# A change to a kernel

A Trainium2 kernel in Tile for eight cores. Each change is traced through the code before it is run; then its result is given, and at the end why.

## The inputs

From the reference program:

~~~python
kernel_name = 'mk_adaln_d1_jaxref_r8_3658cc'
_drawn_inputs = setup_float32
def setup_float32(seed: int=0):
    np.random.seed(seed)
    _w = jnp.asarray
    def _L0_attn_setup():
        import jax, jax.numpy as jnp
        import numpy as np
        N_HEAD = 16
        EPS = 1e-06
        def _linear_attention(q, k, v):
            B, H, D = (q.shape[1], q.shape[2], q.shape[3])
            def step(carry, qkv_t):
                S, z = carry
                qt, kt, vt = qkv_t
                S = S + kt[..., :, None] * vt[..., None, :]
                z = z + kt
                num = jnp.einsum('bhi,bhij->bhj', qt, S)
                den = jnp.sum(qt * z, axis=-1, keepdims=True)
                return ((S, z), num / (den + EPS))
            S0 = jnp.zeros((B, H, D, D), q.dtype)
            z0 = jnp.zeros((B, H, D), q.dtype)
            _, y = jax.lax.scan(step, (S0, z0), (q, k, v))
            return y
        key = jax.random.key(0)
        k1, k2, k3 = jax.random.split(key, 3)
        B, T, C = (2, 256, 128)
        x = jax.random.normal(k1, (B, T, C), dtype=jnp.float32)
        w_attn = jax.random.normal(k2, (C, 3 * C), dtype=jnp.float32) * 0.02
        w_proj = jax.random.normal(k3, (C, C), dtype=jnp.float32) * 0.02
        return {'x': x, 'w_attn': w_attn, 'w_proj': w_proj}
    _L0_attn_in = _L0_attn_setup()
    def _L0_ffn_setup():
        import jax, jax.numpy as jnp
        import numpy as np
        D = 128
        H = 512
        E = 8
        B, N = (2, 256)
        key = jax.random.key(0)
        ks = jax.random.split(key, 5)
        x = jax.random.normal(ks[0], (B, N, D), dtype=jnp.float32)
        W1 = jax.random.normal(ks[1], (E, D, H), dtype=jnp.float32) / np.sqrt(D)
        W2 = jax.random.normal(ks[2], (E, H, D), dtype=jnp.float32) / np.sqrt(H)
        Wg = jax.random.normal(ks[3], (D, E), dtype=jnp.float32) / np.sqrt(D)
        bg = jax.random.normal(ks[4], (E,), dtype=jnp.float32) * 0.01
        return {'x': x, 'W1': W1, 'W2': W2, 'Wg': Wg, 'bg': bg}
    _L0_ffn_in = _L0_ffn_setup()
    _L0_c = _w((lambda *s: np.random.randn(*s).astype(np.float32) * 0.05)(2, 128))
    _L0_wmod = _w((lambda *s: np.random.randn(*s).astype(np.float32) * 0.05)(128, 6 * 128) * 128 ** (-0.5))
    _d = {'L0_attn_x': _L0_attn_in['x'], 'L0_attn_w_attn': _L0_attn_in['w_attn'], 'L0_attn_w_proj': _L0_attn_in['w_proj'], 'L0_ffn_W1': _L0_ffn_in['W1'], 'L0_ffn_W2': _L0_ffn_in['W2'], 'L0_ffn_Wg': _L0_ffn_in['Wg'], 'L0_ffn_bg': _L0_ffn_in['bg'], 'L0_c': _L0_c, 'L0_wmod': _L0_wmod}
    _x0 = _d['L0_attn_x']
    _d['L0_attn_x'] = jax.random.normal(jax.random.fold_in(jax.random.key(0), 1), (2, 2048, 128), dtype=_x0.dtype)
    del _x0
    return _d
def setup_float32(seed=0):
    import zlib
    import numpy as np
    out = dict(_drawn_inputs(seed))
    spreads = {}
    factors = {'L0_attn_w_attn': 8.0, 'L0_attn_w_proj': 8.0, 'L0_ffn_bg': 3.051}
    for name, (base, spread) in spreads.items():
        noise = np.random.default_rng([zlib.crc32(name.encode()), seed]).standard_normal(out[name].shape)
        drawn = base * np.exp(spread * noise) if base else spread * noise
        out[name] = jnp.asarray(drawn.astype(out[name].dtype))
    for name, factor in factors.items():
        out[name] = (out[name] * factor).astype(out[name].dtype)
    return out
def setup_inputs():
    return {k: jnp.asarray(v).astype(jnp.bfloat16) for k, v in setup_float32(0).items()}
~~~

## The kernel

This version passes the check below. Lines that stand in the diff are not repeated here, as marked.

~~~python
import ml_dtypes
import numpy as np
from concourse import bass, mybir
from concourse.libnrt import (
    PhysicalAddress,
    get_dma_mask_from_physical,
    logical_to_physical_core_id,
)
BF = mybir.dt.bfloat16
F32 = mybir.dt.float32
F16 = mybir.dt.float16
U16 = mybir.dt.uint16
ACT = mybir.ActivationFunctionType
OP = mybir.AluOpType
AX = mybir.AxisListType
NC = 4
NE = 8
CAP = 64
STRIDE = 256
EARLYMOD = True
WARM0, WARM2, WARM3 = 9, 9, 3
def input_shard_spec():
    return {
        "L0_attn_x": ("core_a", ("core_b", "hbm"), None),
        "L0_c": ("core_a", None),
    }
def _constants():
    p = np.arange(128)
    cols = {}
# ... lines 30 to 38 stand in the diff
        offs[k] = (at, v.shape[1])
        at += v.shape[1]
        parts.append(np.asarray(v, np.float32))
    packed = np.concatenate(parts, axis=1).astype(ml_dtypes.bfloat16)
    f32 = np.concatenate(
        [
            (p[:, None] // 8 % 4 == np.arange(4)[None, :]).astype(np.float32),
            p[:, None] % CAP
            + float(STRIDE) * (2 * np.arange(4)[None, :] + p[:, None] // CAP),
        ],
        axis=1,
    ).astype(np.float32)
    iota = np.broadcast_to(
        (STRIDE * np.arange(8)[:, None] + np.arange(CAP)[None, :]).reshape(1, -1),
        (128, 8 * CAP),
    ).astype(np.uint16)
    r = np.arange(8)
    prev = ((r[:, None] // 4 == r[None, :] // 4) & (r[None, :] < r[:, None])).astype(
        np.float32
    )
    return packed, offs, f32, np.ascontiguousarray(iota), prev
def kernel(tc, ins, outs):
    nc = tc.nc
    out = outs[0]
    packed, offs, f32c, iotac, prevc = _constants()
    nconst = packed.shape[1]
    d_const = nc.inline_tensor(packed, name="k_packed")
    d_f32 = nc.inline_tensor(f32c, name="k_f32")
    d_iota = nc.inline_tensor(iotac, name="k_iota")
    d_prev = nc.inline_tensor(prevc, name="k_prev")
    V, S, P, T, Y = nc.vector, nc.scalar, nc.gpsimd, nc.tensor, nc.sync
    ET = mybir.EngineType
    def act_table(i):
        S.add_instruction(
            mybir.InstLoadActFuncSet(
                name=nc.get_next_instruction_name(),
                act_func_set_id=i,
                engine=ET.Activation,
                ins=[],
                outs=[],
            )
        )
    with (
        tc.sbuf_pool(name="sb", bufs=1) as sb,
        tc.psum_pool(name="ps", bufs=1) as ps,
        tc.manual_schedule(engines={ET.PE, ET.Activation, ET.DVE, ET.Pool}),
# ... lines 85 to 91 stand in the diff
        x_sb = sb.tile([128, NC, 128], BF, name="x_sb")
        Y.dma_start(x_sb[:], ins["L0_attn_x"][0].rearrange("(c p) d -> p c d", p=128))
        act_table(6)
        c_col = sb.tile([128, 1], BF, name="c_col")
        S.dma_start(c_col[:], ins["L0_c"][0].unsqueeze(1))
        wmod = sb.tile([128, 768], BF, name="wmod")
        Y.dma_start(wmod[:], ins["L0_wmod"][:, :])
        K = sb.tile([128, nconst + 384], BF, name="K")
        S.dma_start(K[:, 0:nconst], d_const[:, :])
        w_proj = sb.tile([128, 128], BF, name="w_proj")
        Y.dma_start(w_proj[:], ins["L0_attn_w_proj"][:, :])
        w_attn = sb.tile([128, 384], BF, name="w_attn")
# ... lines 104 to 111 stand in the diff
        Y.dma_start(bg[:], ins["L0_ffn_bg"][:].unsqueeze(0))
        pid = Y.partition_id()
        prev = sb.tile([128, 8], F32, name="prev")
        Y.dma_start(prev[:], d_prev[bass.ds(pid, 1), :].to_broadcast([128, 8]))
        iota = sb.tile([128, NE * CAP], U16, name="iota")
        Y.dma_start(iota[:], d_iota[:, :])
        w1 = sb.tile([128, NE, 512], BF, name="w1")
        w2 = sb.tile([128, NE, 4, 128], BF, name="w2")
        for h in range(2):
            es = slice(4 * h, 4 * h + 4)
            Y.dma_start(w1[:, es], ins["L0_ffn_W1"][es].rearrange("e d h -> d e h"))
        for h in range(2):
            es = slice(4 * h, 4 * h + 4)
            Y.dma_start(
                w2[:, es], ins["L0_ffn_W2"][es].rearrange("e (p k) d -> p e k d", k=4)
            )
# ... lines 128 to 134 stand in the diff
        ones384 = K[:, nconst : nconst + 384]
        headmask, slotid = kf[:, 0:4], kf[:, 4:8]
        eps = sb.tile([128, 8], F32, name="eps")
        V.memset(ones384, 1.0)
        V.memset(eps[:, 2:8], 0.0)
        V.memset(eps[:, 4:8:2], 1.0)
        V.memset(eps[:, 2:3], 1.0)
        V.memset(eps[:, 0:1], 1e-5)
        V.memset(eps[:, 1:2], 1e-6)
        pay = sb.tile([128, 16], F32, name="pay")
        V.memset(pay[:], 0.0)
        vm = sb.tile([128, 16, 160], BF, name="vm")
        P.memset(vm[:], 0.0)
        onesf = sb.tile([128, 128], F32, name="onesf")
        P.memset(onesf[:], 1.0)
        ident16 = sb.tile([128, 128], F16, name="ident16")
        def warm(n, tile):
            for _ in range(n):
                mm(tile[:, 0:384], ones128, ones384, True, True)
        idle = pa([128, 512], tag="num", name="idle")
        warm(WARM0, idle)
        sil = sb.tile([128, 1], BF, name="sil")
        t0 = sb.tile([128, 1], F32, name="t0")
        t1 = sb.tile([128, 1], F32, name="t1")
        t2 = sb.tile([128, 1], F32, name="t2")
        st1 = sb.tile([128, NC, 6], F32, name="st1")
        mv1 = [sb.tile([128, 2, 2], F32, name=f"mv1{h}") for h in range(2)]
        r1 = [sb.tile([128, 2], F32, name=f"r1{h}") for h in range(2)]
        for h in range(2):
            for c in range(2):
                V.bn_stats(st1[:, 2 * h + c, :], x_sb[:, 2 * h + c, :])
            for c in range(2):
                V.bn_aggr(mv1[h][:, c, :], st1[:, 2 * h + c, :])
        def rstd(r, mv, step):
            if step == 0:
                S.activation(r[:], mv[:, :, 1], ACT.Ln, bias=eps[:, 0:1])
            else:
                S.activation(r[:], r[:], ACT.Exp, scale=-0.5)
        S.activation(t0[:], c_col[:], ACT.Exp, scale=-1.0)
        S.activation(t1[:], t0[:], ACT.Ln, bias=eps[:, 2:3])
        rstd(r1[0], mv1[0], 0)
        S.activation(t2[:], t1[:], ACT.Exp, scale=-1.0)
        rstd(r1[0], mv1[0], 1)
        S.activation(sil[:], c_col[:], ACT.Identity, scale=t2[:])
        rstd(r1[1], mv1[1], 0)
        rstd(r1[1], mv1[1], 1)
        xT = sb.tile([128, 512], BF, name="xT")
        xtp = pa([128, 512], BF, tag="num", name="xtp")
        for c in range(NC):
            T.transpose(xtp[:, c * 128 : c * 128 + 128], x_sb[:, c], ident)
        mps = pa([128, 136], name="mps")
        for n, k in enumerate((0, 1, 3, 4, 2)):
            mm(mps[:, n : n + 1], wmod[:, k * 128 : k * 128 + 128], sil[:], n == 0, n == 4)
        mm(mps[:, 8:136], sil[:].to_broadcast([128, 128]), wmod[:, 640:768], False, True)
        mod = sb.tile([128, 5], F32, name="mod")
        sa, ca1, sbm, cb1, ga0 = (mod[:, i : i + 1] for i in range(5))
        gsb = sb.tile([128, 128], F32, name="gsb")
        xn = sb.tile([128, NC, 128], BF, name="xn")
        tp = [pa([128, 256], BF, name="tp") for _ in range(2)]
        hT = [sb.tile([128, 256], BF, name=f"hT{h}") for h in range(2)]
        for c in range(NC):
            V.tensor_scalar(
                xn[:, c],
                x_sb[:, c],
                mv1[c // 2][:, c % 2, 0:1],
                r1[c // 2][:, c % 2 : c % 2 + 1],
                OP.subtract,
                OP.mult,
            )
            if c == 1:
                V.tensor_tensor(mod[:], mps[:, 0:5], eps[:, 3:8], OP.add)
            T.transpose(tp[c // 2][:, c % 2 * 128 : c % 2 * 128 + 128], xn[:, c], ident)
        S.activation(hT[0][:], tp[0][:], ACT.Identity, bias=sa, scale=ca1)
        V.tensor_scalar(hT[1][:], tp[1][:], ca1, sa, OP.mult, OP.add)
        S.activation(xT[:], xtp[:], ACT.Copy)
        S.activation(gsb[:], mps[:, 8:136], ACT.Copy)
        ga = sb.tile([128, 2], F32, name="ga")
        g = sb.tile([128, 128], F32, name="g")
        gs = sb.tile([128, 128], F32, name="gs")
        P.tensor_scalar(ga[:, 0:1], ga0, 0.0, 2.0, OP.is_ge, OP.mult)
        P.tensor_scalar(ga[:, 0:1], ga[:, 0:1], -1.0, None, OP.add)
        P.tensor_tensor(ga[:, 1:2], ga[:, 0:1], ga0, OP.mult)
        P.tensor_scalar(ga[:, 1:2], ga[:, 1:2], 0.25, None, OP.max)
        P.tensor_tensor(ga[:, 1:2], ga[:, 0:1], ga[:, 1:2], OP.mult)
        wgf = sb.tile([128, 8], F32, name="wgf")
        bgf = sb.tile([1, 8], F32, name="bgf")
        wgp = sb.tile([128, 8], F32, name="wgp")
        sbf = sb.tile([128, 128], F32, name="sbf")
        P.tensor_copy(sbf[:], sbm.to_broadcast([128, 128]))
        P.tensor_copy(wgf[:], wg[:])
        P.tensor_copy(bgf[:], bg[:])
        P.tensor_scalar(wgp[:], wgf[:], cb1, None, OP.mult)
        P.tensor_copy(ident16[:], ident)
        kq = [pa([128, 2, 256], name="kq") for _ in range(2)]
        vtp = pa([128, 4, 128], tag="num", name="vtp")
        wt = pa([128, 128], BF, name="wt")
        wpgT = sb.tile([128, 128], BF, name="wpgT")
        for h in range(2):
            mm(kq[h][:, 0], w_attn[:, 128:256], hT[h][:], True, True)
            mm(kq[h][:, 1], w_attn[:, 0:128], hT[h][:], True, True)
        for h in range(2):
# ... lines 236 to 241 stand in the diff
        qm = [sb.tile([128, 2, 4, 128], BF, name=f"qm{h}") for h in range(2)]
        fkt = sb.tile([128, 4, 128], BF, name="fkt")
# ... lines 244 to 249 stand in the diff
            for j in js:
                o = qm[h][:, :, j, :]
                i = fkq[h][:, 1].rearrange("p (c t) -> p c t", c=2)
                if on_act:
                    S.activation(o, i, ACT.Copy, scale=headmask[:, j : j + 1])
                else:
                    V.tensor_scalar(o, i, headmask[:, j : j + 1], None, OP.mult)
        S.activation(ekq[0][:], kq[0][:], ACT.Exp)
# ... lines 258 to 263 stand in the diff
        qmask(0, (3,), True)
        V.scalar_tensor_tensor(fkq[1][:], kq[1][:], 0.0, ekq[1][:], OP.max, OP.add)
# ... lines 266 to 352 stand in the diff
        sbd = sb.tile([128, 128], BF, name="sbd")
        zbd = sb.tile([128, 128], BF, name="zbd")
        every = sb.tile([128, 8, 16], F32, name="every")
        cct = tc.collective(
            replica_groups=[list(range(8))], shared_outs=[every[:]], sems=1
        )
        with cct as cc:
# ... lines 360 to 398 stand in the diff
        )
        V.reduce_sum(sprev[:], wev[:].rearrange("p r f -> p f r"), axis=AX.X)
        V.tensor_scalar(zbd[:], block, sprev[:, 8:9], None, OP.mult)
        V.tensor_tensor(
            sbd[:].rearrange("p (h j) -> p h j", j=8),
            block.rearrange("p (h j) -> p h j", j=8),
# ... lines 405 to 440 stand in the diff
        nmr = [sb.tile([128, 2], F32, name=f"nmr{h}") for h in range(2)]
# ... lines 442 to 452 stand in the diff
            for c in range(2):
                V.bn_stats(st2[:, 2 * h + c, :], x1c(2 * h + c))
            for c in range(2):
                V.bn_aggr(mv2[h][:, c, :], st2[:, 2 * h + c, :])
            rstd(r2[h], mv2[h], 0)
            rstd(r2[h], mv2[h], 1)
        def b8(t):
            return t[:].unsqueeze(2).to_broadcast([128, 2, 8])
        def e8(t):
            return t.unsqueeze(1).to_broadcast([128, 2, 8])
        def pair(shape, dt, name):
            return [sb.tile(shape, dt, name=f"{name}{h}") for h in range(2)]
        la, lb, lc, ld = (pair([128, 2, 8], F32, f"lo{i}") for i in range(4))
        mx, my = (pair([128, 2], F32, f"mx{i}") for i in range(2))
        oh = pair([128, 2, 8], BF, "oh")
        pr = pair([128, 2, 8], F32, "pr")
        pos = pair([128, 2], F32, "pos")
        p16 = pair([128, 2], F16, "p16")
        H = range(2)
        for h in H:
            V.tensor_tensor(la[h][:], lg[h][:], b8(r2[h]), OP.mult)
        for h in H:
            V.tensor_tensor(lb[h][:], la[h][:], e8(gconst), OP.add)
            V.scalar_tensor_tensor(nmr[h][:], mv2[h][:, :, 0], -1.0, r2[h][:], OP.mult, OP.mult)
            for c in range(2):
                S.activation(
                    xn2[:, 2 * h + c],
                    x1c(2 * h + c),
                    ACT.Identity,
                    bias=nmr[h][:, c : c + 1],
                    scale=r2[h][:, c : c + 1],
                )
        act_table(11)
        for h in H:
            V.reduce_max(mx[h][:], lb[h][:], axis=AX.X)
        for h in H:
            V.tensor_tensor(lc[h][:], lb[h][:], b8(mx[h]), OP.is_ge)
        for h in H:
            V.tensor_tensor(ld[h][:], lc[h][:], e8(w8), OP.mult)
        for h in H:
            V.reduce_max(my[h][:], ld[h][:], axis=AX.X)
        rk = []
        for h in H:
            V.tensor_tensor(oh[h][:], ld[h][:], b8(my[h]), OP.is_equal)
            t = pa([128, 2, 8], name="rk")
            mm(t[:], ident, e8(base), True, False)
            mm(t[:], strict, oh[h][:], False, False)
            mm(t[:, 1], ones128, oh[h][:, 0], False, True)
            rk.append(t)
        for h in H:
            V.tensor_tensor(pr[h][:], rk[h][:], oh[h][:], OP.mult)
        for h in H:
            V.reduce_sum(pos[h][:], pr[h][:], axis=AX.X)
        cnt = pa([128, 2, 8], name="cnt")
        for h in H:
            for c in range(2):
                mm(cnt[:, h], ones128, oh[h][:, c], h + c == 0, h + c == 2)
        cint = sb.tile([1, 1], mybir.dt.int32, name="cint")
        warm(WARM3, idle2)
        W = NE * CAP
        pt = sb.tile([128, NC, W], BF, name="pt")
        hs = [[sb.tile([128, 256], BF, name=f"hs{h}{q}") for q in range(2)] for h in H]
        posr = pair([128, 256], F16, "posr")
        pu = sb.tile([128, 2, 4, 256], BF, name="pu")
        ge = sb.tile([128, 2, 4, 2, 4, CAP], BF, name="ge")
        ys = sb.tile([128, 2, 4, 128], BF, name="ys")
        w1v = w1[:].rearrange("p e (h k) -> p e k h", k=4)
        hg = []
        for h in H:
            t = [pa([128, 256], name="hg") for _ in range(2)]
            for c in (2 * h, 2 * h + 1):
                V.tensor_scalar(pt[:, c], iota[:], pos[h][:, c % 2 : c % 2 + 1], None, OP.is_equal)
                for q in range(2):
                    mm(t[q][:], xn2[:, c], pt[:, c, 256 * q : 256 * q + 256], c % 2 == 0, c % 2 == 1)
            if h == 0:
                V.tensor_reduce(cint[:], cnt[0:1], axis=AX.XY, op=OP.max)
            hg.append(t)
        def modulate(h, q, on_act):
            o, i = hs[h][q][:], hg[h][q][:]
            if on_act:
                S.activation(o, i, ACT.Identity, bias=sbm, scale=cb1)
            else:
                V.tensor_scalar(o, i, cb1, sbm, OP.mult, OP.add)
        def up(h, k2, src=None, dst=None):
            src = src or hs
            wp = pa([128, 2, 4, CAP], name="wp")
            for i in range(2):
                e = 2 * k2 + i
                for k in range(4):
                    mm(
                        wp[:, i, k],
                        w1v[:, e, k],
                        src[h][e // 4][:, e % 4 * CAP : e % 4 * CAP + CAP],
                        i + k == 0,
                        i + k == 4,
                    )
            S.activation(ge[:, h, k2] if dst is None else dst, wp[:], ACT.Gelu_apprx_tanh)
        def down(h, k2, src=None, dst=None, yp=None):
            src = ge[:, h, k2] if src is None else src
            if yp is None:
                yp = pa([128, 128], name="yp")
            for k in range(4):
                for i in range(2):
                    mm(
                        yp[64 * i : 64 * i + 64, :],
                        src[:, i, k],
                        w2[:, 2 * k2 + i, k],
                        k == 0,
                        k == 3,
                        tile_position=(0, 64 * i),
                    )
            V.tensor_tensor(ys[:, h, k2] if dst is None else dst, yp[:], g[:], OP.mult)
        def unsort(h, k2, sel=None, src=None):
            sel = pu[:, h, k2] if sel is None else sel
            src = ys[:, h, k2] if src is None else src
            for c in range(2):
                mm(x1[h][:, c], sel[:, c * 128 : c * 128 + 128], src, False, k2 == 3)
        def rows(h, t=None):
            if t is None:
                t = pa([128, 256], name="prow")
            for c in range(2):
                mm(
                    t[:, c * 128 : c * 128 + 128],
                    p16[h][:, c : c + 1].to_broadcast([128, 128]),
                    ident16[:],
                    c == 0,
                    c == 1,
                )
            V.tensor_copy(posr[h][:], t[:])
        def slots(h, k2):
            V.tensor_scalar(pu[:, h, k2], posr[h][:], slotid[:, k2 : k2 + 1], None, OP.is_equal)
        hd = sb.tile([128, 512], BF, name="hd")
        hm = sb.tile([128, 512], BF, name="hm")
        gd = sb.tile([128, 2, 512], BF, name="gd")
        rd = sb.tile([128, 512], BF, name="rd")
        gdiag = sb.tile([128, 128], BF, name="gdiag")
        def overflow(wp, acc):
            for h in H:
                V.tensor_copy(p16[h][:], pos[h][:])
                rows(h, wp[h][:, 0:256])
            for c in range(NC):
                mm(acc[:, 128 * c : 128 * c + 128], xn2[:, c], ident, c == 0, c == 3)
            V.tensor_scalar(hd[:], acc[:], cb1, sbm, OP.mult, OP.add)
            V.tensor_tensor(gdiag[:], ident, g[:], OP.mult)
            for e in range(NE):
                for h in H:
                    o = hm[:, 256 * h : 256 * h + 256]
                    V.scalar_tensor_tensor(
                        o, posr[h][:], float(STRIDE * e + CAP), hd[:, 256 * h : 256 * h + 256], OP.is_ge, OP.mult
                    )
                    V.scalar_tensor_tensor(o, posr[h][:], float(STRIDE * (e + 1)), o, OP.is_lt, OP.mult)
                for k in range(4):
                    mm(wp[k % 2][:], w1v[:, e, k], hm[:], True, True)
                    S.activation(gd[:, k % 2], wp[k % 2][:], ACT.Gelu_apprx_tanh)
                    mm(acc[:], w2[:, e, k], gd[:, k % 2], e + k == 0, e == NE - 1 and k == 3)
# ... lines 608 to 614 stand in the diff
        for h in H:
            P.memset(near[h][:], 0.0)
            P.memset(far[h][:], 0.0)
# ... lines 618 to 624 stand in the diff
            skip_runtime_bounds_check_because="a count of at most STRIDE tokens",
        )
        with tc.If(most > CAP):
            overflow(spare[:2], spare[2])
        if not EARLYMOD:
            modulate(0, 0, True)
            modulate(0, 1, False)
        up(0, 0)
        up(0, 1)
        modulate(1, 0, False)
        modulate(1, 1, False)
        for h in H:
            V.tensor_copy(p16[h][:], pos[h][:])
        rows(0)
        rows(1)
        slots(0, 0)
        slots(0, 1)
        seq = [(h, k2) for h in H for k2 in range(4)]
        for n in range(0, 8, 2):
            if n + 2 < 8:
                up(*seq[n + 2])
                up(*seq[n + 3])
            if n >= 2:
                unsort(*seq[n - 2])
                unsort(*seq[n - 1])
            if n == 4:
                V.tensor_copy(ob[0][:], x1[0][:])
            down(*seq[n])
            down(*seq[n + 1])
            if n + 2 < 8:
                slots(*seq[n + 2])
                slots(*seq[n + 3])
# ... lines 657 to 664 stand in the diff
        ) as cc:
            for arm in tc.SwitchCoreId([mybir.EngineType.Pool], n=512):
                rank = arm.logical % 8
                dst = logical_to_physical_core_id(arm.logical - rank, arm.node_id_4)
                me = int(arm) % 128
                def count(ranks):
                    return sum(
                        bin(
                            get_dma_mask_from_physical(
                                logical_to_physical_core_id(
                                    arm.logical + k, arm.node_id_4
                                ),
                                me,
                            )
                        ).count("1")
                        for k in ranks
                    )
                if rank == 0:
                    cc.wait_entry_barrier(synchronizes=lands)
                    for h in H:
                        cc.wait_inc(cc.sems[2 * h], count(range(1, 4)), acquire=[near[h][:]])
                        cc.wait_inc(cc.sems[2 * h + 1], count(range(4, 8)), acquire=[far[h][:]])
                else:
                    pad = PhysicalAddress.from_phys(dst, node_id=arm.node_id_4)
                    for h in H:
                        cc.remote_dma(
                            near[h][:, rank - 1] if rank < 4 else far[h][:, rank - 4],
                            ob[h][:],
                            remote_sem=cc.sems[2 * h + (rank >= 4)],
                            pid=pad.pnc,
                            routing_id=pad.rid,
# ... lines 696 to 700 stand in the diff
~~~

## The check

Each version is built for the chip and then run in the instruction-level simulator with its race detector on. The run must end, and the outputs must be finite and agree with the reference within bounds. A version can fail by a data race, a semaphore race, a deadlock, NaN or inf, wrong values, a read of memory that it has not written, or a refusal by the build. The simulator fills memory that was never written with NaN and refuses most reads of bytes that still belong to an earlier tile. Tile gives a tile its slot at its first write; tiles of one tag take their slots in the order in which the code first writes them, while other ready work may be reordered; a deadlock over slots is found when the kernel is built.

## Change 1, to the kernel above

~~~diff
--- before.py
+++ after.py
@@ -30,9 +30,10 @@
     cols["ident"] = np.eye(128)
     cols["block"] = (p[:, None] // 8 == p[None, :] // 8).astype(np.float32)
     cols["strict"] = (p[:, None] < p[None, :]).astype(np.float32)
-    cols["neg"] = np.where(p[:, None] > p[None, :], -3.0e38, 0.0)
+    cols["neg"] = np.where(p[:, None] % 64 > np.arange(64)[None, :], -3.0e38, 0.0)
     cols["w8"] = np.broadcast_to(8.0 - np.arange(8), (128, 8))
     cols["base"] = np.broadcast_to(float(STRIDE) * np.arange(8), (128, 8))
+    cols["tri64"] = (p[:, None] % 64 <= np.arange(64)[None, :]).astype(np.float32)
     cols["tri"] = (p[:, None] <= p[None, :]).astype(np.float32)
     offs, parts, at = {}, [], 0
     for k, v in cols.items():
@@ -85,7 +86,7 @@
     ):
         def pa(shape, dt=F32, tag="s", name=None):
             return ps.tile(
-                shape, dt, tag=tag, bufs={"s": 7, "num": 1}[tag], name=name or tag
+                shape, dt, tag=tag, bufs={"s": 6, "num": 2}[tag], name=name or tag
             )
         def mm(o, lhsT, rhs, start, stop, **kw):
             T.matmul(o, lhsT=lhsT, rhs=rhs, start=start, stop=stop, skip_group_check=True, **kw)
@@ -104,8 +105,8 @@
         Y.dma_start(w_attn[:], ins["L0_attn_w_attn"][:, :])
         kf = sb.tile([128, 8], F32, name="kf")
         Y.dma_start(kf[:], d_f32[:, :])
-        xr = sb.tile([128, NC, 128], BF, name="xr")
-        Y.dma_start(xr[:], ins["L0_attn_x"][0].rearrange("(p c) d -> p c d", c=NC))
+        xr = sb.tile([128, 2, 256], BF, name="xr")
+        Y.dma_start(xr[:], ins["L0_attn_x"][0].rearrange("(h p c) d -> p h c d", h=2, c=2).rearrange("p h c d -> p h (c d)"))
         wg = sb.tile([128, 8], BF, name="wg")
         Y.dma_start(wg[:], ins["L0_ffn_Wg"][:, :])
         bg = sb.tile([1, 8], BF, name="bg")
@@ -128,7 +129,7 @@
         def const(name):
             a, n = offs[name]
             return K[:, a : a + n]
-        ident, tri, strict = const("ident"), const("tri"), const("strict")
+        ident, tri, strict = const("ident"), const("tri64"), const("strict")
         block, neg, w8, base = const("block"), const("neg"), const("w8"), const("base")
         triones = K[:, nconst - 128 : nconst + 384]
         ones128 = K[:, nconst : nconst + 128]
@@ -236,6 +237,10 @@
             for c in range(2):
                 mm(vtp[:, 2 * h + c], hT[h][:, c * 128 : c * 128 + 128], w_attn[:, 256:384], h + c == 0, h + c == 2)
         T.transpose(wt[:], w_proj[:], ident)
+        wgc = sb.tile([128, 8], F32, name="wgc")
+        whl = sb.tile([128, 2, 8], BF, name="whl")
+        wph = sb.tile([128, 2, 8], BF, name="wph")
+        wpg = sb.tile([128, 128], BF, name="wpg")
         ekq = [sb.tile([128, 2, 256], BF, name=f"ekq{h}") for h in range(2)]
         nkq = sb.tile([128, 2, 256], F32, name="nkq")
         fkq = [sb.tile([128, 2, 256], BF, name=f"fkq{h}") for h in range(2)]
@@ -244,6 +249,7 @@
         vdiag = vm[:].rearrange("p b (j s) -> p b j s", s=40)[:, :, :, 0:8]
         gpsb = sb.tile([128, 24], F32, name="gpsb")
         gconst = gpsb[:, 8:16]
+        fq = [fkq[h][:, 1].rearrange("p (c i t) -> p c i t", c=2, i=2) for h in range(2)]
         def fk(c):
             return fkq[c // 2][:, 0, c % 2 * 128 : c % 2 * 128 + 128]
         def qmask(h, js, on_act=False):
@@ -258,6 +264,12 @@
         S.activation(nkq[:], kq[1][:], ACT.Relu, scale=-1.0)
         S.activation(wpgT[:], wt[:], ACT.Identity, scale=ga[:, 1:2])
         S.activation(ekq[1][:], nkq[:], ACT.Exp, scale=-1.0)
+        gps = pa([128, 16], name="gps")
+        mm(gps[:, 0:8], onesf[:], wgp[:], True, True)
+        mm(gps[:, 8:16], sbf[:], wgf[:], False, False)
+        mm(gps[:, 8:16], onesf[0:1, :], bgf[:], False, True)
+        wp2 = pa([128, 128], BF, name="wp2")
+        T.transpose(wp2[:], wpgT[:], ident)
         V.tensor_scalar(ekq[0][:], ekq[0][:], 1.0, None, OP.min)
         V.scalar_tensor_tensor(fkq[0][:], kq[0][:], 0.0, ekq[0][:], OP.max, OP.add)
         qmask(0, range(3))
@@ -266,87 +278,91 @@
         S.activation(
             vdiag, vtp[:].rearrange("p c (g j d) -> p (c g) j d", g=4, j=4), ACT.Copy
         )
-        A = [sb.tile([128, 4, 512], BF, name=f"A{c}") for c in range(NC)]
-        def mask(c):
-            sc = [pa([128, 512], name="sc") for _ in range(4)]
-            for gr in range(4):
-                if plan[c][gr] == "A":
+        S.activation(gpsb[:, 0:16], gps[:], ACT.Copy)
+        S.activation(wpg[:], wp2[:], ACT.Copy)
+        P.tensor_scalar(wgc[:], gpsb[:, 0:8], -1.0 / 128, None, OP.mult)
+        P.tensor_tensor(wgc[:], wgc[:], wgp[:], OP.add)
+        P.tensor_copy(whl[:, 0], wgc[:])
+        P.tensor_tensor(whl[:, 1], wgc[:], whl[:, 0], OP.subtract)
+        A = [sb.tile([128, 4, 2, 4, 64], BF, name=f"A{h}") for h in range(2)]
+        plan = ["AAAV", "AAAV"]
+        def scores(h, grs):
+            sc = {gr: pa([128, 2, 4, 64], name="sc") for gr in grs}
+            for gr in grs:
+                if plan[h][gr] == "A":
                     mm(
-                        sc[gr][:].rearrange("p (j t) -> p j t", j=4),
+                        sc[gr][:].rearrange("p c j t -> p (c j) t"),
                         ident,
-                        neg.unsqueeze(1).to_broadcast([128, 4, 128]),
+                        neg.unsqueeze(1).to_broadcast([128, 8, 64]),
                         True,
                         False,
                     )
+            for c in range(2):
+                for gr in grs:
+                    rows_ = slice(32 * gr, 32 * gr + 32)
+                    for i in range(2):
+                        ts_ = slice(64 * i, 64 * i + 64)
+                        mm(
+                            sc[gr][ts_, c],
+                            fk(2 * h + c)[rows_, ts_],
+                            qm[h][rows_, c, :, ts_],
+                            plan[h][gr] == "V" and c == 0,
+                            True,
+                            tile_position=(32 * gr, 64 * i),
+                        )
             return sc
-        def scores(c, sc):
-            for gr in range(4):
-                rows = slice(32 * gr, 32 * gr + 32)
-                mm(
-                    sc[gr][:],
-                    fk(c)[rows],
-                    qm[c // 2][rows, c % 2].rearrange("p j t -> p (j t)"),
-                    plan[c][gr] == "V",
-                    True,
-                    tile_position=(32 * gr, 0),
+        def evac(h, sc, gr):
+            if plan[h][gr] == "A":
+                S.activation(A[h][:, gr], sc[gr][:], ACT.Relu)
+            else:
+                V.tensor_tensor(
+                    A[h][:, gr].rearrange("p c j t -> p (c j) t"),
+                    sc[gr][:].rearrange("p c j t -> p (c j) t"),
+                    tri.unsqueeze(1).to_broadcast([128, 8, 64]),
+                    OP.mult,
                 )
-        def relu(c, sc, gs_):
-            for gr in gs_:
-                if plan[c][gr] == "A":
-                    S.activation(A[c][:, gr], sc[gr][:], ACT.Relu)
-                else:
-                    V.tensor_tensor(
-                        A[c][:, gr].rearrange("p (j t) -> p j t", j=4),
-                        sc[gr][:].rearrange("p (j t) -> p j t", j=4),
-                        tri.unsqueeze(1).to_broadcast([128, 4, 128]),
-                        OP.mult,
-                    )
         def av(c):
             for j in range(4):
-                for gr in range(4):
-                    mm(
-                        num[32 * gr : 32 * gr + 32, c * 128 : c * 128 + 128],
-                        vm[:, c * 4 + gr, 32 * j : 32 * j + 32],
-                        A[c][:, gr, j * 128 : j * 128 + 128],
-                        c == 0 and j == 0,
-                        False,
-                        tile_position=(0, 32 * gr),
-                    )
+                for i in range(2):
+                    ts_ = slice(64 * i, 64 * i + 64)
+                    for gr in range(4):
+                        mm(
+                            num[i][32 * gr : 32 * gr + 32, c],
+                            vm[ts_, c * 4 + gr, 32 * j : 32 * j + 32],
+                            A[c // 2][ts_, gr, c % 2, j],
+                            c + j == 0,
+                            False,
+                            tile_position=(64 * i, 32 * gr),
+                        )
         def vplain(c):
             return vdiag[:, 4 * c : 4 * c + 4]
-        plan = ["AVAA", "AVAA", "AVAA", "VAVA"]
-        sc0 = mask(0)
-        scores(0, sc0)
-        sc1 = mask(1)
-        scores(1, sc1)
-        relu(0, sc0, (0, 1, 2))
-        qmask(1, range(4))
+        sc0 = scores(0, range(4))
         ktp = pa([128, 512], BF, tag="num", name="ktp")
         for c in range(NC):
             T.transpose(ktp[:, c * 128 : c * 128 + 128], fk(c), ident)
+        evac(0, sc0, 0)
         S.activation(fkt[:].rearrange("p c d -> p (c d)"), ktp[:], ACT.Copy)
-        relu(0, sc0, (3,))
-        relu(1, sc1, (0, 1))
-        stp = pa([128, 4, 128], name="stp")
-        zT = pa([128, 512], name="zT")
+        qmask(1, range(4))
+        evac(0, sc0, 3)
+        evac(0, sc0, 1)
+        evac(0, sc0, 2)
+        tot = pa([128, 136], name="tot")
         for c in range(NC):
-            mm(stp[:, 3], fkt[:, c], vplain(c), c == 0, c == 3)
+            mm(tot[:, 0:128], fkt[:, c], vplain(c), c == 0, c == 3)
         for c in range(NC):
-            mm(zT[:, c * 128 :], fkt[:, c], triones[:, 0 : 512 - 128 * c], c == 0, c == 3)
+            mm(tot[:, 128:129], fkt[:, c], ones128[:, 0:1], False, c == 3)
         ptmp = sb.tile([128, 128], F32, name="ptmp")
-        V.tensor_tensor(ptmp[:], stp[:, 3], block, OP.mult)
+        V.tensor_tensor(ptmp[:], tot[:, 0:128], block, OP.mult)
+        V.tensor_copy(pay[:, 8:9], tot[:, 128:129])
+        V.reduce_sum(pay[:, 0:8], ptmp[:].rearrange("p (h j) -> p j h", j=8), axis=AX.X)
+        st = [pa([128, 4, 128], name="st") for _ in range(2)]
+        for c in range(NC):
+            mm(st[0][:, c], fkt[0:64, c], vplain(c)[0:64], c == 0, c == 3)
         for c in range(3):
-            mm(stp[:, c], fkt[:, c], vplain(c), False, True)
-        V.reduce_sum(pay[:, 0:8], ptmp[:].rearrange("p (h j) -> p j h", j=8), axis=AX.X)
-        V.tensor_copy(pay[:, 8:9], zT[:, 511:512])
-        relu(1, sc1, (2, 3))
-        num = pa([128, 512], tag="num", name="num")
-        av(0)
-        wgc = sb.tile([128, 8], F32, name="wgc")
-        whl = sb.tile([128, 2, 8], BF, name="whl")
-        wph = sb.tile([128, 2, 8], BF, name="wph")
-        wpg = sb.tile([128, 128], BF, name="wpg")
-        sl = sb.tile([128, 3, 128], BF, name="sl")
+            mm(st[1][:, c], fkt[:, c], vplain(c), c == 0, c == 2)
+        sc1 = scores(1, range(4))
+        num = [pa([128, NC, 64], tag="num", name="num") for _ in range(2)]
+        sl = sb.tile([128, 2, 4, 128], BF, name="sl")
         qz = [sb.tile([128, 256], BF, name=f"qz{h}") for h in range(2)]
         wev = sb.tile([128, 8, 9], F32, name="wev")
         sprev = sb.tile([128, 9], F32, name="sprev")
@@ -360,39 +376,48 @@
             inc = cc.remote_dma_broadcast_einops(
                 every[:], pay[:], remote_sem=cc.sems[0], repeat="R p f -> S p R f"
             )
-            sc2 = mask(2)
-            scores(2, sc2)
-            V.tensor_tensor(
-                sl[:], stp[:, 0:3], block.unsqueeze(1).to_broadcast([128, 3, 128]), OP.mult
-            )
-            relu(2, sc2, range(4))
+            zT = pa([128, 512], name="zT")
+            for c in range(NC):
+                mm(zT[:, c * 128 :], fkt[:, c], triones[:, 0 : 512 - 128 * c], c == 0, c == 3)
+            for n in range(2):
+                V.tensor_tensor(
+                    sl[:, n, 0 : 4 - n],
+                    st[n][:, 0 : 4 - n],
+                    block.unsqueeze(1).to_broadcast([128, 4 - n, 128]),
+                    OP.mult,
+                )
+            evac(1, sc1, 0)
+            evac(1, sc1, 1)
+            evac(1, sc1, 3)
+            evac(1, sc1, 2)
             for h in range(2):
                 V.tensor_tensor(qz[h][:], zT[:, 256 * h : 256 * h + 256], fkq[h][:, 1], OP.mult)
+            av(0)
             av(1)
-            sc3 = mask(3)
-            scores(3, sc3)
-            relu(3, sc3, range(4))
-            gps = pa([128, 16], name="gps")
-            mm(gps[:, 0:8], onesf[:], wgp[:], True, True)
-            mm(gps[:, 8:16], sbf[:], wgf[:], False, False)
-            mm(gps[:, 8:16], onesf[0:1, :], bgf[:], False, True)
-            S.activation(gpsb[:, 0:16], gps[:], ACT.Copy)
-            wp2 = pa([128, 128], BF, name="wp2")
-            T.transpose(wp2[:], wpgT[:], ident)
-            S.activation(wpg[:], wp2[:], ACT.Copy)
-            P.tensor_scalar(wgc[:], gpsb[:, 0:8], -1.0 / 128, None, OP.mult)
-            P.tensor_tensor(wgc[:], wgc[:], wgp[:], OP.add)
-            P.tensor_copy(whl[:, 0], wgc[:])
-            P.tensor_tensor(whl[:, 1], wgc[:], whl[:, 0], OP.subtract)
-            den = pa([128, 512], name="den")
+            gp2 = pa([128, 8], name="gp2")
+            for n in range(2):
+                mm(gp2[:], wpgT[:], whl[:, n], n == 0, n == 1)
+            S.activation(gpsb[:, 16:24], gp2[:], ACT.Copy)
+            P.tensor_copy(wph[:, 0], gpsb[:, 16:24])
+            P.tensor_tensor(wph[:, 1], gpsb[:, 16:24], wph[:, 0], OP.subtract)
+            P.tensor_scalar(gs[:], gsb[:], 0.0, 2.0, OP.is_ge, OP.mult)
+            P.tensor_scalar(gs[:], gs[:], -1.0, None, OP.add)
+            P.tensor_tensor(g[:], gsb[:], gs[:], OP.mult)
+            P.tensor_scalar(g[:], g[:], 0.25, None, OP.max)
+            P.tensor_tensor(g[:], g[:], gs[:], OP.mult)
+            for c in range(NC):
+                mm(num[1][:, c], sl[:, 0, c], fq[c // 2][:, c % 2, 1], False, False)
+            den = [pa([128, 256], name="den") for _ in range(2)]
             for h in range(2):
-                mm(den[:, 256 * h : 256 * h + 256], block, qz[h][:], h == 0, False)
+                mm(den[h][:], block, qz[h][:], True, False)
+            for c in range(3):
+                for i in range(2):
+                    for h in range(2):
+                        a, b = max(2 * h, c + 1), 2 * h + 2
+                        if a < b:
+                            mm(num[i][:, a:b], sl[:, 1, c], fq[h][:, a - 2 * h :, i], False, False)
             av(2)
-            for c in range(3):
-                for h in range(2):
-                    a, b = max(128 * (c + 1), 256 * h), 256 * h + 256
-                    if a < b:
-                        mm(num[:, a:b], sl[:, c], fkq[h][:, 1, a - 256 * h : b - 256 * h], False, False)
+            av(3)
             cc.wait_inc(cc.sems[0], inc, acquire=[every[:]])
         V.tensor_tensor(
             wev[:], every[:, :, 0:9], prev[:].unsqueeze(2).to_broadcast([128, 8, 9]), OP.mult
@@ -405,36 +430,34 @@
             sprev[:, 0:8].unsqueeze(1).to_broadcast([128, 16, 8]),
             OP.mult,
         )
-        gp2 = pa([128, 8], name="gp2")
-        for n in range(2):
-            mm(gp2[:], wpgT[:], whl[:, n], n == 0, n == 1)
-        for h in range(2):
-            mm(den[:, 256 * h : 256 * h + 256], zbd[:], fkq[h][:, 1], False, True)
-        av(3)
-        for h in range(2):
-            mm(num[:, 256 * h : 256 * h + 256], sbd[:], fkq[h][:, 1], False, True)
-        rden = sb.tile([128, 512], F32, name="rden")
-        S.activation(rden[:], den[:], ACT.Ln, bias=eps[:, 1:2])
-        S.activation(rden[:], rden[:], ACT.Exp, scale=-1.0)
-        S.activation(gpsb[:, 16:24], gp2[:], ACT.Copy)
-        P.tensor_copy(wph[:, 0], gpsb[:, 16:24])
-        P.tensor_tensor(wph[:, 1], gpsb[:, 16:24], wph[:, 0], OP.subtract)
-        P.tensor_scalar(gs[:], gsb[:], 0.0, 2.0, OP.is_ge, OP.mult)
-        P.tensor_scalar(gs[:], gs[:], -1.0, None, OP.add)
-        P.tensor_tensor(g[:], gsb[:], gs[:], OP.mult)
-        P.tensor_scalar(g[:], g[:], 0.25, None, OP.max)
-        P.tensor_tensor(g[:], g[:], gs[:], OP.mult)
+        rden = [sb.tile([128, 256], F32, name=f"rden{h}") for h in range(2)]
         yT = sb.tile([128, 512], BF, name="yT")
-        V.tensor_tensor(yT[:], num[:], rden[:], OP.mult)
+        for h in range(2):
+            mm(den[h][:], zbd[:], fkq[h][:, 1], False, True)
+        for h in range(2):
+            for i in range(2):
+                mm(num[i][:, 2 * h : 2 * h + 2], sbd[:], fq[h][:, :, i], False, True)
+        for h in range(2):
+            S.activation(rden[h][:], den[h][:], ACT.Ln, bias=eps[:, 1:2])
+            S.activation(rden[h][:], rden[h][:], ACT.Exp, scale=-1.0)
+        yb = yT[:].rearrange("p (c i t) -> p c i t", i=2, t=64)
+        for h in range(2):
+            for i in range(2):
+                V.tensor_tensor(
+                    yb[:, 2 * h : 2 * h + 2, i],
+                    num[i][:, 2 * h : 2 * h + 2],
+                    rden[h][:].rearrange("p (c i t) -> p c i t", c=2, i=2)[:, :, i],
+                    OP.mult,
+                )
         x1 = [pa([128, 2, 128], name="x1") for _ in range(2)]
-        xv = xT[:].rearrange("p (t c) -> p c t", c=NC)
+        xv = xT[:].rearrange("p (h t c) -> p h c t", h=2, c=2)
         lg = [pa([128, 2, 8], name="lg") for _ in range(2)]
         for h in range(2):
-            mm(x1[h][:].rearrange("p c d -> p (c d)"), ident, xr[:, 2 * h : 2 * h + 2].rearrange("p c d -> p (c d)"), True, False)
+            mm(x1[h][:].rearrange("p c d -> p (c d)"), ident, xr[:, h], True, False)
         for c in range(NC):
             for n in range(2):
-                mm(lg[c // 2][:, c % 2], xv[:, c], whl[:, n], c % 2 == 0 and n == 0, False)
-        yv = yT[:].rearrange("p (t c) -> p c t", c=NC)
+                mm(lg[c // 2][:, c % 2], xv[:, c // 2, c % 2], whl[:, n], c % 2 == 0 and n == 0, False)
+        yv = yT[:].rearrange("p (h t c) -> p h c t", h=2, c=2)
         st2 = sb.tile([128, NC, 6], F32, name="st2")
         mv2 = [sb.tile([128, 2, 2], F32, name=f"mv2{h}") for h in range(2)]
         r2 = [sb.tile([128, 2], F32, name=f"r2{h}") for h in range(2)]
@@ -442,11 +465,12 @@
         xn2 = sb.tile([128, NC, 128], BF, name="xn2")
         def x1c(c):
             return x1[c // 2][:, c % 2]
-        for c in range(NC):
-            mm(x1c(c), yv[:, c], wpg[:], False, False)
-        for c in range(NC):
-            for n in range(2):
-                mm(lg[c // 2][:, c % 2], yv[:, c], wph[:, n], False, True)
+        for h in range(2):
+            for c in range(2):
+                mm(x1[h][:, c], yv[:, h, c], wpg[:], False, False)
+            for c in range(2):
+                for n in range(2):
+                    mm(lg[h][:, c], yv[:, h, c], wph[:, n], False, True)
         idle2 = pa([128, 512], tag="num", name="idle2")
         warm(WARM2, idle2)
         for h in range(2):
@@ -608,7 +632,7 @@
             V.tensor_copy(rd[:], acc[:])
             for c in range(NC):
                 mm(x1c(c), rd[:, 128 * c : 128 * c + 128], gdiag[:], False, False)
-        ov = out[:].rearrange("b (r p c) d -> p (b r) c d", r=4, p=128)
+        ov = out[:].rearrange("b (r h p c) d -> p (b r) h c d", r=4, h=2, p=128)
         ob = [sb.tile([128, 2, 128], BF, name=f"ob{h}") for h in range(2)]
         near = [sb.tile([128, 3, 2, 128], BF, name=f"near{h}") for h in range(2)]
         far = [sb.tile([128, 4, 2, 128], BF, name=f"far{h}") for h in range(2)]
@@ -618,7 +642,7 @@
         if EARLYMOD:
             modulate(0, 0, True)
             modulate(0, 1, False)
-        spare = [pa([128, 512], name="spare") for _ in range(3)]
+        spare = [pa([128, 512], tag=t, name="spare") for t in ("s", "s", "num")]
         most = nc.values_load(
             cint[0:1, 0:1],
             engines=[ET.PE, ET.Activation, ET.DVE],
@@ -657,8 +681,8 @@
         unsort(1, 2)
         unsort(1, 3)
         V.tensor_copy(ob[1][:], x1[1][:])
-        Y.dma_start(ov[:, 0, 0:2], ob[0][:])
-        S.dma_start(ov[:, 0, 2:4], ob[1][:])
+        Y.dma_start(ov[:, 0, 0], ob[0][:])
+        S.dma_start(ov[:, 0, 1], ob[1][:])
         lands = [t[:] for h in H for t in (near[h], far[h])]
         with tc.collective(
             replica_groups=[list(range(8))], shared_outs=lands, sems=4
@@ -696,5 +720,5 @@
                             dma_engine_mask=get_dma_mask_from_physical(me, dst),
                         )
         for h in H:
-            Y.dma_start(ov[:, 1:4, 2 * h : 2 * h + 2], near[h][:])
-            Y.dma_start(ov[:, 4:8, 2 * h : 2 * h + 2], far[h][:])
+            Y.dma_start(ov[:, 1:4, h], near[h][:])
+            Y.dma_start(ov[:, 4:8, h], far[h][:])
~~~

### Trace

1. Hunks in order.
- Constants: `neg` shrinks from 128 to 64 columns, and a 64-column `tri64` goes in before `tri`.
- `pa`: tag "s" 7→6 slots, "num" 1→2.
- `xr`: new shape [128,2,256] and new token order.
- `tri` now names `tri64`.
- `wgc`, `whl`, `wph`, `wpg` are declared earlier; `fq` is a view of `fkq`.
- `gps`, `wp2` and their Pool work move ahead of the scores.
- Scores, evacuation and `av` are rebuilt on 64-token blocks with `tile_position=(32*gr, 64*i)` and `(64*i, 32*gr)`; `tot` and `st` replace `stp`.
- The collective body gets `zT`, `sl`, `gp2`, `den` and all four `av` calls.
- Division is split by half, and `yb`, `xv`, `yv` are reindexed.
- `spare` takes tags s, s, num.
- `ov` and the output DMAs use an h axis.

2. Constants. `triones = K[:, nconst - 128 : nconst + 384]` needs a 128-wide triangle last. Order is now … `base`, `tri64`, `tri`, so `tri` is still last, and nconst is unchanged because 64+64 replaces 128. Mask: key p%64, query t, -3e38 where key > query; `tri64` is 1 where key ≤ query. The two agree.

3. Slots of tag "s", in first-write order: mps, tp×2, kq×2, wt, gps, wp2, sc0×4, tot, st×2, sc1×4, zT, gp2, den×2, x1×2, lg×2, rk×2, cnt, hg×4, spare×2, wp, prow, yp.
- At gps, mps and both tp have been read by ACT and DVE instructions earlier in the code; kq0 and kq1 are live, so it fits.
- At sc0 the kq readers (`fkq`), the gps copy and the wp2 copy all precede.
- sc0 plus tot makes 5. The sc0 evacuations and the tot reads stand before st; st×2 plus sc1×4 fills 6.

4. Question: zT is a seventh tile, and its matmuls come in PE order before any reader of st or sc1. Does that close a cycle? It needs one of st[0], st[1], sc1 released. `sl[:, n, ...]` on DVE reads st[0], whose PE writes precede zT; `evac(1, sc1, 0)` on ACT reads sc1, also written already. The first DVE instruction that needs zT is `qz`, after both `sl` instructions. DVE therefore reaches `sl` without zT and frees a slot. PE waits, and no cycle forms.

5. Later slots.
- gp2 follows the readers of zT, st and sc1 in the code.
- den×2 are read by Ln before x1. x1×2 and lg×2 make 4; x1, rk×2, cnt make 5.
- With hg, x1×2, cnt and hg0×2 make 5. `cint` reads cnt before the second hg pair, giving x1×2 + hg×4 = 6.
- At spare, `modulate(0, …)` has read the first pair, so x1×2, hg×2 and spare×2 make 6. The third spare goes to "num" beside idle2, both free of num[0] and num[1] by then.
- up(0,0) and up(0,1) again make 6, and `modulate(1, …)` then frees two for the prow tiles.
"num" itself: idle, xtp, vtp, ktp are all consumed before num[0] and num[1] are first written in `av(0)`. idle2 waits for the yT reads, which PE already needs through `yv`.

6. Row tiles against banks. The Trainium skill's PSUM page says that TensorE writes from different row tiles into one bank collide. In `scores`, row tile 32*gr writes only `sc[gr]`; i selects column tile and partitions 64i to 64i+63. In `av`, row tile 64*i writes only `num[i]`, and gr selects the column tile. `st[0]` alone takes the 64-row `fkt[0:64, c]` matmuls, and `st[1]` the 128-row ones. Full-array writes also enter `sc[gr]` (mask) and `num[i]` (`sl`, `sbd`), but a full-array matmul occupies every row group, including those of the small tile, so it is no disjoint row tile running beside it. No two disjoint row tiles write one tile.

7. Written bits.
- sc[3] (plan "V"): start at c=0 for i=0 clears quadrants 0 and 1, and for i=1 quadrants 2 and 3; c=1 without start overwrites. sc[0..2]: the mask starts all 512 columns and the scores add.
- num[i]: start when c+j==0, once per quadrant gr. Columns of chunks 2 and 3 are clear when `sl[:, 0, c]` writes them, so that write overwrites; `av(2)` and `av(3)` then add. For chunk 0 of num[1], av comes first and `sl` adds.
- tot: column 128 is written without start after the column 0 to 127 group cleared the bank, so c=0 overwrites and c=1..3 add. st[0] and st[1] start once at c=0.
- den[h] starts at `block` and adds `zbd`.

8. Indices by hand. `scores`, h=0, c=1, gr=2, i=1: lhsT `fk(1)[64:96, 64:128]` is [32,64], rhs `qm[0][64:96, 1, :, 64:128]` is [32,4,64], out [64,4,64]. `av(3)`, i=1, gr=3, j=2: `vm[64:128, 15, 64:96]` holds head 2 at columns 80 to 87, hence row 16 of the group; rhs `A[1][64:128, 3, 1, 2]` is [64,64]. The state loop: c=0,h=0 gives a=1,b=2 with `fq[0][:, 1:, i]`; c=1,h=0 is empty; c=2,h=1 gives a=3,b=4 with `fq[1][:, 1:, i]`. Earlier chunks reach both halves through `sl[:,1,c]`, and the first half of the same chunk reaches i=1 through `sl[:,0,c]`. Causality is complete. `sl[:,1,3]` is neither written nor read.

9. Is any moved read ahead of its writer? gps reads onesf, wgp, sbf, wgf, bgf, all Pool writes above it. wp2 reads wpgT, which `S.activation(wpgT…)` writes just before. `whl` is written by Pool before gp2. `wph` and `g` are written inside the collective, before `lg` and `down`. `gpsb` is allocated before its copy. ones128's first column comes from `V.memset(ones384, 1.0)`.

10. Operand rules. Each new DVE instruction with a PSUM input has only one: tot×block, the copy of `tot[:, 128:129]`, st×block, zT×fkq, sc×tri, num×rden (rden lies in SBUF). Pool reads only SBUF. Outputs stay within 512 fp32. The 32×64 and 64×32 tiles start at multiples of 32 and 64; the TensorE page allows positions in 32-row and 32-column strips. It does not list which mixed sizes the builder accepts.

11. Token order. xr, xv, yv and ov all use token = 256h + 2p + c. `xv[:, c // 2, c % 2]` gives stride-2 columns of half h, matching `lg[h][:, c]` and `x1[h][:, c]`. `yb` writes token 128c + 64i + t, which `yv` then reads. `ov[:, 1:4, h]` is [128,3,2,128], like near[h]. Routing counts per half may differ from before; above CAP the `overflow` branch runs with the same layout, so values hold.

12. SBUF: A falls from 16 KiB to 8 KiB a partition while `sl` grows by 1.25 KiB, so space shrinks overall.

13. Weighing. No fault was found. The riskiest new access is zT as a seventh live tile over six slots, closed by `V.tensor_tensor(sl[:, n, 0 : 4 - n], …)`, which needs nothing from zT. Second are the 64-row `av` tiles, closed by the split into `num[i]`. Remaining doubt lies in how the builder treats the mixed tile sizes. The forecast is a pass.

Verdict before the run: it passes the check (chance of passing: 82 in 100).

### Result

The version passed the check.

## Why change 1 passed

A near version deadlocked:

~~~text
concourse.bass_interp.DeadlockException: Deadlock detected!
Tile spare_729 (needed by I-737, BassTileConditionalBlock from kernel.py::643) is waiting for a slot of tag 's' of pool 'ps' (bufs=6); only 4 of that tag's slots are held (by hg_704, hg_705, x1_567, x1_568), but this control-flow block can't start until as many are free as its body uses.
If the tiles on a line above must be live at the same time, raise bufs= for their tag or give some of them another tag.
Core 0, ins I-886, InstMatmult from kernel.py::92 deadlocked waiting for instruction I-746, InstMatmult from kernel.py::92 to start in instruction I-886
[cut]
~~~

From that version to this one (the hunks that bear on the fault; 8 others are left out):

~~~diff
--- before.py
+++ after.py
@@ -297,38 +298,38 @@
                         False,
                     )
-            for gr in (0, 2, 1, 3):
-                rows_ = slice(32 * gr, 32 * gr + 32)
-                for i in range(2):
-                    ts_ = slice(64 * i, 64 * i + 64)
-                    mm(
-                        sc[gr // 2][ts_, gr % 2],
-                        fk(c)[rows_, ts_],
-                        qm[c // 2][rows_, c % 2, :, ts_],
-                        plan[c][gr // 2] == "V" and gr % 2 == 0,
-                        True,
-                        tile_position=(32 * gr, 64 * i),
-                    )
+            for c in range(2):
+                for gr in grs:
+                    rows_ = slice(32 * gr, 32 * gr + 32)
+                    for i in range(2):
+                        ts_ = slice(64 * i, 64 * i + 64)
+                        mm(
+                            sc[gr][ts_, c],
+                            fk(2 * h + c)[rows_, ts_],
+                            qm[h][rows_, c, :, ts_],
+                            plan[h][gr] == "V" and c == 0,
+                            True,
+                            tile_position=(32 * gr, 64 * i),
+                        )
             return sc
-        def evac(c, sc, u):
-            if plan[c][u] == "A":
-                S.activation(A[c][:, u], sc[u][:], ACT.Relu)
+        def evac(h, sc, gr):
+            if plan[h][gr] == "A":
+                S.activation(A[h][:, gr], sc[gr][:], ACT.Relu)
             else:
                 V.tensor_tensor(
-                    A[c][:, u].rearrange("p g j t -> p (g j) t"),
-                    sc[u][:].rearrange("p g j t -> p (g j) t"),
+                    A[h][:, gr].rearrange("p c j t -> p (c j) t"),
+                    sc[gr][:].rearrange("p c j t -> p (c j) t"),
                     tri.unsqueeze(1).to_broadcast([128, 8, 64]),
                     OP.mult,
                 )
         def av(c):
-            for i in range(2):
-                ts_ = slice(64 * i, 64 * i + 64)
-                at = c % 2 * 128 + 64 * i
-                for j in range(4):
+            for j in range(4):
+                for i in range(2):
+                    ts_ = slice(64 * i, 64 * i + 64)
                     for gr in range(4):
                         mm(
-                            num[c // 2][32 * gr : 32 * gr + 32, at : at + 64],
+                            num[i][32 * gr : 32 * gr + 32, c],
                             vm[ts_, c * 4 + gr, 32 * j : 32 * j + 32],
-                            A[c][ts_, gr // 2, gr % 2, j],
-                            c % 2 + i + j == 0,
+                            A[c // 2][ts_, gr, c % 2, j],
+                            c + j == 0,
                             False,
                             tile_position=(64 * i, 32 * gr),
@@ -635,5 +643,5 @@
             modulate(0, 0, True)
             modulate(0, 1, False)
-        spare = [pa([128, 512], name="spare") for _ in range(3)]
+        spare = [pa([128, 512], tag=t, name="spare") for t in ("s", "s", "num")]
         most = nc.values_load(
             cint[0:1, 0:1],
~~~

The near version broke at the `with tc.If(most > CAP):` block. The message points to the rule: a control-flow block cannot start until as many slots of a tag are free as its body uses for tiles that do not hold one already.

The near version took all three `spare` tiles from tag "s". The message shows bufs=6, with four slots held by two `x1` and two `hg` tiles, leaving two free for three. The two `hg` tiles are likely the h=1 pair, because `modulate(0, ...)` stands before the block and `modulate(1, ...)` after it. The `x1` tiles stay live until the `ob` copies. Nothing that could free a slot comes before the block, so the build finds a deadlock.

Here `tag=t` over `("s", "s", "num")` asks for two: 4 + 2 = 6. The third goes to "num", whose two slots hold at most `idle2` by then. The kernel before the change had seven "s" slots, so 4 + 3 = 7 fitted.

The same near diff also gives each row tile its own tile: `sc[gr // 2]` became `sc[gr]` and `num[c // 2]` became `num[i]`. The Trainium skill's PSUM page says that different row tiles may not access one bank at the same time. The near version failed at build, so its sharing was not run.

On a chip. No chip run of this version is shown, and a pass in the simulator leaves that open.

The trace in hindsight. Step 5 decided it: "x1×2, hg×2 and spare×2 make 6", with the third tile in "num" beside `idle2`. The near run's four holders confirm the first half of that count. Step 13 ranks `zT` first, while the near version broke at the `If` block; both places hold in this version. The pass settles the doubt in steps 10 and 13 about whether the builder accepts the mixed tile sizes. Step 11's remark on `overflow` can be checked, since the last lines of that function stand in the diff; the printed result does not say whether that branch was taken.

To carry over. When a change cuts the slots of a PSUM tag, add the tiles still live at each control-flow block to all other tiles of that tag that its body uses, since Tile wants slots for those free before the block starts. Count as live any tile first written before the block whose last use, read or write, stands after it.
